# A change to a kernel

A Trainium2 kernel in raw Bass. Each change is traced through the code before it is run; then its result is given, and at the end why.

## The inputs

From the reference program:

~~~python
kernel_name = 'mk_adj_ffn_d2_adj_r2_2debf4'
~~~

The reference program's inputs, by name, type and shape:

~~~text
x: float32 [16, 512, 128]
adj: float32 [512, 512]
L0_gnn_W1: float32 [256, 128]
L0_gnn_b1: float32 [256]
L0_gnn_g1: float32 [256]
L0_gnn_be1: float32 [256]
L0_gnn_W2: float32 [128, 256]
L0_gnn_b2: float32 [128]
L0_gnn_g2: float32 [128]
L0_gnn_be2: float32 [128]
L0_ffn_Wg: float32 [8, 128]
L0_ffn_bg: float32 [8]
L0_ffn_W1: float32 [8, 512, 128]
L0_ffn_b1: float32 [8, 512]
L0_ffn_W2: float32 [8, 128, 512]
L0_ffn_b2: float32 [8, 128]
L1_gnn_Wg0: float32 [128, 128]
L1_gnn_bg0: float32 [128]
L1_gnn_Wg1: float32 [128, 128]
L1_gnn_bg1: float32 [128]
L1_gnn_Wih: float32 [4, 512, 128]
L1_gnn_Whh: float32 [4, 512, 128]
L1_gnn_bih: float32 [4, 512]
L1_gnn_bhh: float32 [4, 512]
L1_ffn_Wr: float32 [128, 8]
L1_ffn_br: float32 [8]
L1_ffn_W1: float32 [8, 128, 256]
L1_ffn_b1: float32 [8, 256]
L1_ffn_W2: float32 [8, 256, 128]
L1_ffn_b2: float32 [8, 128]
L1_ffn_gamma: float32 [128]
L1_ffn_beta: float32 [128]
~~~

## The kernel

This version passes the check below. Parts that the changes do not touch are left out, as marked.

~~~python
from contextlib import ExitStack
import concourse.bass as bass
from concourse import mybir
F32 = mybir.dt.float32
F32R = mybir.dt.float32r
I32 = mybir.dt.int32
ALU = mybir.AluOpType
ACT = mybir.ActivationFunctionType
AX = mybir.AxisListType
P = 128
B, S, D = 16, 512, 128
T = B
N = S
# ... lines 14 to 17 left out
E = 8
FH = 512
FJ = FH // P
GH = 256
GJ = GH // P
EW = 2 * GH
# ... lines 24 to 35 left out
def staggered(eng, n, parts):
    edge = max(2, -(-max(lag for _, lag in parts) // 2) * 2)
    for t in range(edge):
        for fn, lag in parts:
            if t >= lag:
                fn(t - lag, (t - lag) % 2)
    with eng.Fori(edge // 2, n // 2) as i:
        for u in range(2):
            for fn, lag in parts:
                fn(i * 2 + (u - lag), (u - lag) % 2)
    for t in range(n, n + max(lag for _, lag in parts)):
        for fn, lag in parts:
            if t - lag < n:
                fn(t - lag, (t - lag) % 2)
# ... lines 50 to 72 left out
class Norm:
    def __init__(self, nc, ctx, name, ps, ident, epst):
        self.nc, self.ps, self.ident, self.epst = nc, ps, ident, epst
        def sb(n, s):
            return ctx.enter_context(nc.sbuf_tensor(f"{name}_{n}", s, F32))
        def sem(n):
            return ctx.semaphore(nc, f"{name}_{n}")
# ... lines 80 to 94 left out
        self.normed = sem("normed")
        self.back = sem("back")
        self.out_free = sem("out_free")
    def turn(self, pe):
        def fn(t, u):
            pe.wait_ge(self.src_ready, t + 3)
            pe.wait_ge(self.normed, t + 1)
            for k in range(K):
                ins = pe.transpose(self.ps[u][:, k * P:(k + 1) * P],
                                   self.src[:, u, k * P:(k + 1) * P], self.ident[:, :])
            ins.then_inc(self.turned, 1)
        return fn
    def turn_back(self, pe):
        def fn(t, u):
            pe.wait_ge(self.normed, t + 3)
            pe.wait_ge(self.out_free, t + 1)
            for k in range(K):
                ins = pe.transpose(self.ps[2 + u][:, k * P:(k + 1) * P], self.xt[:, u, k, :],
                                   self.ident[:, :])
            ins.then_inc(self.back, 1)
        return fn
    def moments(self, dve):
        def fn(t, u):
            dve.wait_ge(self.turned, t + 3)
            for k in range(K):
                ins = dve.bn_stats(self.stats[:, u, k, :], self.ps[u][:, k * P:(k + 1) * P])
            ins.then_inc(self.stats_done, 1)
            dve.wait_ge(self.stats_done, t + 1)
            dve.memset(self.gate[:, 0:1], 0.0)
            for k in range(K):
                ins = dve.bn_aggr(self.mv[:, u, k, :], self.stats[:, u, k, :])
            ins.then_inc(self.mv_done, 1)
        return fn
    def scales(self, dve):
        def fn(t, u):
            dve.wait_ge(self.sd_done, t + 1)
            dve.reciprocal(self.rs[:, u, :], self.sd[:, u, :]).then_inc(self.rs_done, 1)
            dve.wait_ge(self.rs_done, t + 1)
            dve.scalar_tensor_tensor(self.nmr[:, u, :], self.mv[:, u, :, 0], -1.0, self.rs[:, u, :],
                                     ALU.mult, ALU.mult).then_inc(self.nmr_done, 1)
        return fn
    def deviations(self, act):
        def fn(t, u):
            act.wait_ge(self.mv_done, t + 1)
            act.activation(self.sd[:, u, :], self.mv[:, u, :, 1], ACT.Sqrt,
                           bias=self.epst[:, 0:1]).then_inc(self.sd_done, 1)
        return fn
    def scale(self, act):
        def fn(t, u):
            act.wait_ge(self.nmr_done, t + 1)
            act.wait_ge(self.back, t + 1)
            for k in range(K):
                ins = act.activation(self.xt[:, u, k, :], self.ps[u][:, k * P:(k + 1) * P],
                                     ACT.Identity, bias=self.nmr[:, u, k:k + 1],
                                     scale=self.rs[:, u, k:k + 1])
            ins.then_inc(self.normed, 1)
        return fn
# ... lines 152 to 155 left out
def prepare(nc, ps, d, res):
    with Stage() as ctx:
        def sb(n, s, dt=F32):
            return ctx.enter_context(nc.sbuf_tensor(f"p_{n}", s, dt))
        def sem(n):
            return ctx.semaphore(nc, f"p_{n}")
        anat = sb("anat", [P, K, N])
        at = sb("at", [P, K, N])
        raw = sb("raw", [P, H1 + C1 * P])
# ... lines 165 to 179 left out
        cst, idn, ain, win, vin = (sem(n) for n in ("cst", "idn", "ain", "win", "vin"))
# ... lines 181 to 197 left out
        def _(sp):
# ... lines 199 to 203 left out
            sp.dma_start(raw[:], d["gw"]).then_inc(win, 16)
# ... lines 205 to 215 left out
        def _(dve):
# ... lines 217 to 225 left out
            for k in range(K):
                for m in (anat, at):
                    blk = m[:, k, k * P:(k + 1) * P]
                    dve.tensor_tensor(blk, blk, ident[:, :], ALU.add).then_inc(plus, 1)
            dve.wait_ge(plus, 2 * K)
            dve.tensor_reduce(rsum[:, :], anat[:], AX.X, ALU.add).then_inc(sums, 1)
            dve.tensor_reduce(csum[:, :], at[:], AX.X, ALU.add).then_inc(sums, 1)
# ... lines 233 to 236 left out
            dve.tensor_reduce(dia[:, :], scr[:], AX.X, ALU.add).then_inc(sums, 1)
            dve.tensor_tensor(deg1[:, :], rsum[:, :], csum[:, :], ALU.add).then_inc(sums, 1)
            dve.wait_ge(sums, 4 + K)
            dve.tensor_tensor(deg[:, :], deg1[:, :], dia[:, :], ALU.subtract).then_inc(degs, 1)
# ... lines 241 to 250 left out
            for k in range(K):
                dve.wait_ge(hi, k + 1)
                dve.tensor_tensor(res.ahL[:, k, :], ahat[:, k, :], res.ahH[:, k, :].bitcast(F32),
                                  ALU.subtract).then_inc(lo, 1)
            dve.wait_ge(hi, K + 1)
            dve.tensor_tensor(res.gwL[:], raw[:], res.gwH[:].bitcast(F32), ALU.subtract).then_inc(lo, 1)
# ... lines 257 to 263 left out
        def _(act):
# ... lines 265 to 269 left out
            act.wait_ge(win, 16)
            act.activation(res.gwH[:], raw[:], ACT.Copy).then_inc(hi, 1)
# ... lines 272 to 282 left out
def three(pe, out, hi, lo, rhi, rlo, start, stop):
    pe.matmul(out, lo, rhi, start=start, stop=False)
    pe.matmul(out, hi, rlo, start=False, stop=False)
    return pe.matmul(out, hi, rhi, start=False, stop=stop)
def first_graph(nc, ps, res, Y1, d):
    with Stage() as ctx:
        def sb(n, s, dt=F32):
            return ctx.enter_context(nc.sbuf_tensor(f"b_{n}", s, dt))
        def sem(n):
            return ctx.semaphore(nc, f"b_{n}")
        xn = sb("xn", [P, 2, K, P])
        xH = sb("xH", [P, 2, K, P], F32R)
        xL = sb("xL", [P, 2, K, P], F32R)
        gH = sb("gH", [P, 2, N], F32R)
        gL = sb("gL", [P, 2, N], F32R)
        normed, xh, xl = sem("normed"), sem("xh"), sem("xl")
# ... lines 299 to 306 left out
        def _(act):
            act.sem_inc(gh, 2)
            act.sem_inc(yev, 2)
            def norm(t, u):
                act.wait_ge(xl, t + 1)
                for k in range(K):
                    ins = act.activation(xn[:, u, k, :], res.xt[:, bass.ds(t * K + k, 1), :],
                                         ACT.Identity, bias=res.nmr0[:, bass.ds(t * K + k, 1)],
                                         scale=res.rs0[:, bass.ds(t * K + k, 1)])
                ins.then_inc(normed, 1)
                act.wait_ge(normed, t + 1)
                act.wait_ge(agg, t + 1)
                act.activation(xH[:, u], xn[:, u], ACT.Copy).then_inc(xh, 1)
# ... lines 320 to 323 left out
            def evac(t, u):
# ... lines 325 to 331 left out
        def _(dve):
            dve.sem_inc(xl, 2)
            dve.sem_inc(gl, 2)
            def x_lo(t, u):
                dve.wait_ge(xh, t + 1)
                dve.wait_ge(agg, t + 1)
                dve.tensor_tensor(xL[:, u], xn[:, u], xH[:, u].bitcast(F32), ALU.subtract).then_inc(xl, 1)
            def agg_lo(t, u):
                dve.wait_ge(gh, t + 3)
                dve.wait_ge(y, t + 1)
                dve.tensor_tensor(gL[:, u, :], ps[u][:, :], gH[:, u, :].bitcast(F32),
                                  ALU.subtract).then_inc(gl, 1)
# ... lines 344 to 350 left out
        def _(pe):
            pe.sem_inc(agg, 2)
            pe.sem_inc(y, 2)
            def aggregate(t, u):
                pe.wait_ge(xl, t + 3)
# ... lines 356 to 368 left out
def batch_norm_scales(dve, act, sems, stats, c_n, mv, sd, rs, s, t, gamma, beta, epst, role):
    aggd, sdd, rsd, sdone, tmp, ready = sems
    if role == "dve":
# ... lines 372 to 380 left out
        dve.tensor_tensor(t[:, :], beta, rs[:, :], ALU.subtract).then_inc(ready, 1)
# ... lines 382 to 384 left out
def second_graph(nc, ps, res, Y1, Y2):
    with Stage() as ctx:
        def sb(n, s, dt=F32):
            return ctx.enter_context(nc.sbuf_tensor(f"c_{n}", s, dt))
        def sem(n):
            return ctx.semaphore(nc, f"c_{n}")
# ... lines 391 to 393 left out
        hH = sb("hH", [P, 2, C1, N], F32R)
        hL = sb("hL", [P, 2, C1, N], F32R)
# ... lines 396 to 399 left out
        def _(act):
# ... lines 401 to 404 left out
            def hidden(t, u):
                act.wait_ge(hl, t + 1)
                for c in range(C1):
                    ins = act.activation(h[:, u, c, :], Y1[:, c, cols(t)], ACT.Relu,
                                         bias=t1[:, c:c + 1], scale=s1[:, c:c + 1])
                ins.then_inc(hf, 1)
            def evac(t, u):
# ... lines 412 to 414 left out
            staggered(act, B, [(hidden, 0), (evac, 2)])
        @block.vector
        def _(dve):
# ... lines 418 to 420 left out
            def parts(t, u):
                dve.wait_ge(hf, t + 1)
                dve.wait_ge(y, t + 1)
                dve.tensor_copy(hH[:, u], h[:, u]).then_inc(hh, 1)
                dve.wait_ge(hh, t + 1)
                dve.tensor_tensor(hL[:, u], h[:, u], hH[:, u].bitcast(F32), ALU.subtract).then_inc(hl, 1)
            def stats(t, u):
                dve.wait_ge(yev, t + 3)
                dve.bn_stats(res.st2[:, 0, bass.ds(t, 1), :], Y2[:, cols(t)]).then_inc(sts, 1)
            staggered(dve, B, [(parts, 0), (stats, 2)])
        @block.tensor
        def _(pe):
            pe.sem_inc(y, 2)
            def project(t, u):
                pe.wait_ge(hl, t + 3)
                pe.wait_ge(yev, t + 1)
                for c in range(C1):
                    o = H1 + c * P
                    ins = three(pe, ps[u][:, :], res.gwH[:, o:o + P], res.gwL[:, o:o + P],
                                hH[:, u, c, :], hL[:, u, c, :], c == 0, c == C1 - 1)
                ins.then_inc(y, 1)
            staggered(pe, B, [(project, 0)])
def gate_stage(nc, ps, res, Y, fwH, fwL, d, scratch):
    with Stage() as ctx:
        def sb(n, s, dt=F32):
            return ctx.enter_context(nc.sbuf_tensor(f"d_{n}", s, dt))
        def sem(n):
            return ctx.semaphore(nc, f"d_{n}")
        ln = Norm(nc, ctx, "dln", ps, res.ident, res.epst)
# ... lines 450 to 454 left out
        raw = sb("raw", [P, 2, N])
        bg = sb("bg", [P, E])
        rank = sb("rank", [P, E])
        G = B * K
        sc, eq, o1, o2 = (sb(n, [P, G, E]) for n in ("sc", "eq", "o1", "o2"))
        m1, m2, mx, ex, den, p1, p2 = (sb(n, [P, G]) for n in ("m1", "m2", "mx", "ex", "den", "p1", "p2"))
        ct = sb("ct", [P, N])
        bn = [sem(n) for n in ("bn_aggr", "bn_sd", "bn_rs", "bn_s", "bn_ms", "bn_ready")]
        tmpd, xgd, xnd, gated, copied, win, gin, whi, wlo, rk = (sem(n) for n in (
            "tmpd", "xgd", "xnd", "gated", "copied", "win", "gin", "whi", "wlo", "rk"))
# ... lines 465 to 468 left out
        def _(sp):
            sp.dma_start(wg[:], d["wg"]).then_inc(gin, 16)
            sp.dma_start(bg[:], d["bg"][0].partition_broadcast(P)).then_inc(gin, 16)
            for t in range(pieces):
                if t >= 2:
                    sp.wait_ge(wlo, t - 1)
                sp.dma_start(raw[:, t % 2, :], d["fw"][:, t * N:(t + 1) * N]).then_inc(win, 16)
                sp.wait_ge(win, 16 * (t + 1))
# ... lines 477 to 481 left out
        def _(pool):
# ... lines 483 to 488 left out
            def weights(t, u):
                pool.wait_ge(whi, t + 1)
                pool.tensor_tensor(fwL[:, cols(t)], raw[:, u, :], fwH[:, cols(t)].bitcast(F32),
                                   ALU.subtract).then_inc(wlo, 1)
            staggered(pool, B, [(keep_x, 1), (weights, 1)])
        @block.scalar
        def _(act):
            act.sem_inc(ln.normed, 2)
            act.sem_inc(ln.out_free, 2)
            batch_norm_scales(None, act, bn, res.st2, 1, mv, sd, rs, s2, t2, None, None, res.epst, "act")
            act.wait_ge(bn[5], 1)
            def normed(t, u):
                act.wait_ge(ln.src_ready, t + 1)
                act.activation(tmp[:, u, :], Y[:, cols(t)], ACT.Identity, bias=t2[:, 0:1],
                               scale=s2[:, 0:1]).then_inc(tmpd, 1)
            def evac(t, u):
                ln.wait_out(act, t)
# ... lines 506 to 512 stand in the diff
            act.activation(ct[:, :], ps[5][:, :], ACT.Copy).then_inc(ctev, 1)
        @block.vector
        def _(dve):
            dve.sem_inc(ln.src_ready, 2)
            dve.sem_inc(xnd, 2)
            batch_norm_scales(dve, None, bn, res.st2, 1, mv, sd, rs, s2, t2, res.cols("gg2"),
                              res.cols("gbe2"), res.epst, "dve")
            def add(t, u):
                dve.wait_ge(tmpd, t + 1)
                ln.wait_src(dve, t)
                dve.wait_ge(copied, t + 1)
                dve.tensor_tensor(ln.src[:, u, :], tmp[:, u, :], res.X[:, cols(t)],
                                  ALU.add).then_inc(ln.src_ready, 1)
            def weights_hi(t, u):
                dve.wait_ge(win, t * 16 + 16)
                dve.tensor_copy(fwH[:, cols(t)], raw[:, u, :]).then_inc(whi, 1)
            def store(t, u):
                dve.wait_ge(ln.out_free, t + 3)
                dve.tensor_copy(Y[:, cols(t)], xg[:, u, :]).then_inc(xnd, 1)
            staggered(dve, B, [(add, 1), (store, 4), (ln.scales(dve), 3), (weights_hi, 1),
                               (ln.moments(dve), 2)])
            done = [0]
            def then(ins):
                ins.then_inc(step, 1)
                done[0] += 1
                dve.wait_ge(step, done[0])
            def wide(a):
                return a.unsqueeze(2).to_broadcast([P, G, E])
            def over(a):
                return a.unsqueeze(1).to_broadcast([P, G, E])
            dve.wait_ge(gin, 32)
            dve.wait_ge(rk, E)
            dve.wait_ge(gated, B + 2)
            then(dve.tensor_tensor(sc[:], ps[4][:].rearrange("p (g e) -> p g e", e=E), over(bg[:]), ALU.add))
            then(dve.tensor_reduce(m1[:], sc[:], AX.X, ALU.max))
            then(dve.tensor_tensor(eq[:], sc[:], wide(m1[:]), ALU.is_equal))
# ... lines 549 to 551 left out
            then(dve.scalar_tensor_tensor(sc[:], o1[:], -BIG, sc[:], ALU.mult, ALU.add))
            then(dve.tensor_reduce(m2[:], sc[:], AX.X, ALU.max))
            then(dve.tensor_tensor(eq[:], sc[:], wide(m2[:]), ALU.is_equal))
            then(dve.tensor_tensor(eq[:], eq[:], over(rank[:]), ALU.mult))
            then(dve.tensor_tensor(den[:], m2[:], m1[:], ALU.subtract))
# ... lines 557 to 559 left out
            then(dve.tensor_scalar(den[:], ex[:], 1.0, None, ALU.add))
# ... lines 561 to 564 left out
            then(dve.tensor_tensor(sc[:], o1[:], o2[:], ALU.add))
        @block.tensor
        def _(pe):
# ... lines 568 to 571 left out
            def gate(t, u):
                pe.wait_ge(ln.out_free, t + 3)
                for k in range(K):
                    ins = pe.matmul(ps[4][:, bass.ds((t * K + k) * E, E)], xg[:, u, k * P:(k + 1) * P],
                                    wg[:, :], start=True, stop=True)
                ins.then_inc(gated, 1)
            staggered(pe, B, [(ln.turn_back(pe), 3), (ln.turn(pe), 1), (gate, 5)])
# ... lines 579 to 583 left out
def experts(nc, ps, res, Y, fwH, fwL, scratch):
    Q = E * FJ
    R = 4
    with Stage() as ctx:
        def sb(n, s, dt=F32):
            return ctx.enter_context(nc.sbuf_tensor(f"e_{n}", s, dt))
        def sem(n):
            return ctx.semaphore(nc, f"e_{n}")
        xH, xL = sb("xH", [P, 2, N], F32R), sb("xL", [P, 2, N], F32R)
        hf = sb("hf", [P, 2, N])
        hH, hL = sb("hH", [P, R, N], F32R), sb("hL", [P, R, N], F32R)
# ... lines 595 to 597 left out
        xh, xl = sem("x_high"), sem("x_low")
        m1, m2 = sem("hidden_sums"), sem("hidden_used")
        hfd, hha, hhd, lod = sem("hidden"), sem("high_act"), sem("high_dve"), sem("low")
# ... lines 601 to 604 left out
        def _(sp):
            def load(t):
                sp.dma_start(cb[:, bass.ds(t % 2, 1)].rearrange("p o k e n -> p (o k e n)"),
                             cdram[bass.ds(t * K, K), :].rearrange("a m -> (a m)").partition_broadcast(P))\
                    .then_inc(cbl, 16)
                sp.wait_ge(cbl, t * 16 + 16)
            for t in range(B):
                if t >= 2:
                    sp.wait_ge(yrd, (t - 1) * E + 2)
                load(t)
        @block.gpsimd
        def _(pool):
            pool.sem_inc(xadd, 2)
            with pool.Fori(0, B) as t:
                for e in range(1, E):
# ... lines 620 to 624 left out
                    pool.tensor_tensor(acc[:, :], tmp[:, 0, :] if e == 1 else acc[:, :], tmp[:, e % 2, :],
                                       ALU.add).then_inc(xadd, 1)
        @block.scalar
        def _(act):
            act.sem_inc(hfd, R)
            act.sem_inc(hha, FJ - 1)
            with act.Fori(0, B) as t:
                for q in range(Q):
                    c = t * Q + q
                    e, j = q // FJ, q % FJ
                    act.wait_ge(m1, c + 1)
# ... lines 636 to 639 left out
                    if j < FJ - 1:
                        act.wait_ge(m2, c + 1)
# ... lines 642 to 644 left out
        def _(dve):
# ... lines 646 to 648 left out
            def split_x(t):
                dve.tensor_copy(xH[:, bass.ds(t % 2, 1), :], Y[:, cols(t)].unsqueeze(1)).then_inc(xh, 1)
                dve.wait_ge(xh, t + 1)
                dve.tensor_tensor(xL[:, bass.ds(t % 2, 1), :], Y[:, cols(t)].unsqueeze(1),
                                  xH[:, bass.ds(t % 2, 1), :].bitcast(F32), ALU.subtract).then_inc(xl, 1)
            def weigh(t, e):
                dve.wait_ge(m2, t * Q + (e * FJ + FJ + R))
                dve.wait_ge(cbl, t * 16 + 16)
                dve.wait_ge(xadd, t * (E - 1) + (1, 2, 3, 3, 4, 5, 6, 7)[e])
                dve.scalar_tensor_tensor(tmp[:, e % 2, :].rearrange("p (k n) -> p k n", n=P),
# ... lines 659 to 661 left out
                                         ALU.add, ALU.mult).then_inc(yrd, 1)
# ... lines 663 to 666 left out
            def body(t, first=False, last=False):
                for q in range(Q):
# ... lines 669 to 671 left out
                    dve.wait_ge(m2, c + 1)
                    if j == FJ - 1:
                        dve.tensor_copy(hH[:, q % R, :], hf[:, q % 2, :]).then_inc(hhd, 1)
# ... lines 675 to 677 left out
                    dve.tensor_tensor(hL[:, q % R, :], hf[:, q % 2, :], hH[:, q % R, :].bitcast(F32),
                                      ALU.subtract).then_inc(lod, 1)
# ... lines 680 to 683 left out
                    if q == Q // 2 and not last:
                        if not first:
                            dve.wait_ge(m1, t * Q)
# ... lines 687 to 695 left out
        def _(pe):
            pe.sem_inc(m2, R)
            def first(t, q):
                c = t * Q + q
                if q == 0:
                    pe.wait_ge(xl, t + 1)
# ... lines 702 to 707 left out
                three(pe, ps[q % R][:, :].unsqueeze(1), fwH[:, w], fwL[:, w], *x, True, True).then_inc(m1, 1)
            def second(t, q):
# ... lines 710 to 716 left out
                ins.then_inc(m2, 1)
# ... lines 718 to 729 left out
def third_graph(nc, ps, res, d):
    with Stage() as ctx:
        def sb(n, s, dt=F32):
            return ctx.enter_context(nc.sbuf_tensor(f"f_{n}", s, dt))
        def sem(n):
            return ctx.semaphore(nc, f"f_{n}")
        ln = Norm(nc, ctx, "fln", ps, res.ident, res.epst)
        raw = sb("raw", [P, K, N])
# ... lines 738 to 741 left out
        xH, xL = sb("xH", [P, 2, N], F32R), sb("xL", [P, 2, N], F32R)
# ... lines 743 to 745 left out
        hH, hL = sb("hH", [P, 2, N], F32R), sb("hL", [P, 2, N], F32R)
        ain, gin, lin, wh, wl, lwh, lwl, bias = (sem(n) for n in (
            "adj_in", "graph_in", "lstm_in", "w_high", "w_low", "lstm_high", "lstm_low", "bias"))
        xh, hh, hl = sem("x_high"), sem("h_high"), sem("h_low")
# ... lines 750 to 758 left out
        def _(sp):
            sp.dma_start(raw[:], d["adjT"]).then_inc(ain, 16)
# ... lines 761 to 763 left out
            for t in range(pieces):
                if t < K:
                    sp.wait_ge(wl, t + 1)
                else:
                    sp.wait_ge(lwl, t - K + 1)
                sp.dma_start(raw[:, t % K, :], d["lw"][:, t * N:(t + 1) * N]).then_inc(lin, 16)
                sp.wait_ge(lin, 16 * (t + 1))
        @block.gpsimd
        def _(pool):
# ... lines 773 to 776 left out
            def weights(t):
                pool.wait_ge(lin, 16 * (t + 1))
                pool.tensor_copy(res.lwH[:, t * N:(t + 1) * N], raw[:, t % K, :]).then_inc(lwh, 1)
                pool.wait_ge(lwh, t + 1)
                pool.tensor_tensor(res.lwL[:, t * N:(t + 1) * N], raw[:, t % K, :],
                                   res.lwH[:, t * N:(t + 1) * N].bitcast(F32), ALU.subtract).then_inc(lwl, 1)
# ... lines 783 to 786 left out
        def _(act):
            act.sem_inc(ln.normed, 2)
            act.wait_ge(ain, 16)
            for k in range(K):
                act.activation(aH[:, k, :], raw[:, k, :], ACT.Copy).then_inc(wh, 1)
            act.wait_ge(gin, 48)
            act.activation(gH[:], graw[:], ACT.Copy).then_inc(wh, 1)
            def x_hi(t, u):
                ln.wait_out(act, t)
                act.wait_ge(za[0], t + 1)
                act.activation(xH[:, u, :], ps[2 + u][:, :], ACT.Copy).then_inc(xh, 1)
            def z_hi(y):
                def fn(t, u):
                    act.wait_ge(zfd[y], t + 2)
                    act.wait_ge(ab[y], t + 1)
                    act.activation(zH[y][:, u, :], zf[y][:, :], ACT.Copy).then_inc(zh[y], 1)
                return fn
            def h_hi(t, u):
                act.wait_ge(ab[0], t + 3)
                act.wait_ge(za[1], t + 1)
                act.activation(hH[:, u, :], ps[5][:, :], ACT.Relu).then_inc(hh, 1)
# ... lines 808 to 813 left out
        def _(dve):
# ... lines 815 to 820 left out
            for k in range(K):
                dve.wait_ge(wh, k + 1)
                dve.tensor_tensor(aL[:, k, :], raw[:, k, :], aH[:, k, :].bitcast(F32),
                                  ALU.subtract).then_inc(wl, 1)
            dve.wait_ge(wh, K + 1)
            dve.tensor_tensor(gL[:], graw[:], gH[:].bitcast(F32), ALU.subtract).then_inc(wl, 1)
            dve.tensor_tensor(res.lb[:, :], res.cols("bih"), res.cols("bhh"), ALU.add).then_inc(bias, 1)
            def x_lo(t, u):
                dve.wait_ge(xh, t + 1)
                dve.wait_ge(za[0], t + 1)
                dve.tensor_tensor(xL[:, u, :], ps[2 + u][:, :], xH[:, u, :].bitcast(F32),
                                  ALU.subtract).then_inc(ln.out_free, 1)
            def z(y):
                def fn(t, u):
                    dve.wait_ge(za[y], t + 3)
                    dve.wait_ge(zl[y], t + 1)
                    dve.tensor_tensor(zf[y][:, :].rearrange("p (k n) -> p k n", n=P),
                                      ps[4 + 2 * y][:, :].rearrange("p (k n) -> p k n", n=P),
                                      gb[:, y, :].unsqueeze(1).to_broadcast([P, K, P]),
                                      ALU.add).then_inc(zfd[y], 1)
                return fn
            def z_lo(y):
                def fn(t, u):
                    dve.wait_ge(zh[y], t + 1)
                    dve.tensor_tensor(zL[y][:, u, :], zf[y][:, :], zH[y][:, u, :].bitcast(F32),
                                      ALU.subtract).then_inc(zl[y], 1)
                return fn
            def h_lo(t, u):
                dve.wait_ge(hh, t + 1)
                dve.scalar_tensor_tensor(hL[:, u, :], ps[5][:, :], 0.0, hH[:, u, :].bitcast(F32),
                                         ALU.max, ALU.subtract).then_inc(hl, 1)
            def out_lo(t, u):
                dve.wait_ge(oh, t + 1)
                dve.scalar_tensor_tensor(res.HL[:, cols(t)], ps[7][:, :], 0.0,
                                         res.HH[:, cols(t)].bitcast(F32), ALU.max,
                                         ALU.subtract).then_inc(ol, 1)
# ... lines 857 to 859 left out
        def _(pe):
            for s in (ln.turned, ln.back, za[0], za[1], ab[0], ab[1]):
                pe.sem_inc(s, 2)
            pe.wait_ge(wl, K + 1)
            def project(y):
                def fn(t, u):
                    if y == 0:
                        pe.wait_ge(ln.out_free, t + 3)
                    else:
                        pe.wait_ge(hl, t + 2)
                    pe.wait_ge(zfd[y], t + 1)
                    for k in range(K):
                        h, lo = ((xH, xL), (hH, hL))[y]
                        ins = three(pe, ps[4 + 2 * y][:, k * P:(k + 1) * P], h[:, u, k * P:(k + 1) * P],
                                    lo[:, u, k * P:(k + 1) * P], gH[:, y, :], gL[:, y, :], True, True)
                    ins.then_inc(za[y], 1)
                return fn
            def aggregate(y):
                def fn(t, u):
                    pe.wait_ge(zl[y], t + 2)
                    pe.wait_ge((hl, ol)[y], t + 1)
                    for k in range(K):
                        w = slice(k * P, (k + 1) * P)
                        ins = three(pe, ps[5 + 2 * y][:, :], zH[y][:, u, w], zL[y][:, u, w], aH[:, k, :],
                                    aL[:, k, :], k == 0, k == K - 1)
                    ins.then_inc(ab[y], 1)
# ... lines 886 to 895 left out
        self.before = before
        self.recur_before = recur_before
        self.after = before + groups * len(self.units)
# ... lines 899 to 910 left out
def lstms(nc, ps, res):
    R = 4
    with Stage() as ctx:
        def sb(n, s, dt=F32):
            return ctx.enter_context(nc.sbuf_tensor(f"g_{n}", s, dt))
        def sem(n):
            return ctx.semaphore(nc, f"g_{n}")
# ... lines 918 to 943 left out
        def _(pe):
            def emit(w, g):
                for i, (s, c) in enumerate(w.units):
# ... lines 947 to 958 left out
                    xh, xl = w.tokens(res.HH, g, c, s), w.tokens(res.HL, g, c, s)
# ... lines 960 to 998 left out
        def _(dve):
            dve.sem_inc(outd, R)
            def update(w, g, i):
# ... lines 1002 to 1015 left out
                dve.tensor_tensor(C[:, c, 0:n], IG[:, u, 0:n], C[:, c, 0:n], ALU.add).then_inc(cell, 1)
            def output(w, g, i):
# ... lines 1018 to 1029 left out
                dve.tensor_tensor(lo, w.shaped(hf[:, u, 0:n]), hi.bitcast(F32),
                                  ALU.subtract).then_inc(outd, 1)
# ... lines 1032 to 1038 left out
def routing(nc, ps, res, XN, d, rt):
    with Stage() as ctx:
        def sb(n, s, dt=F32):
            return ctx.enter_context(nc.sbuf_tensor(f"h_{n}", s, dt))
        def sem(n):
            return ctx.semaphore(nc, f"h_{n}")
        ln = Norm(nc, ctx, "hln", ps, res.ident, res.epst)
# ... lines 1046 to 1050 left out
        names = ("logit", "ex", "rw", "ratio", "over", "scale", "z", "ex2", "w2", "eq", "o1", "o2", "masked",
                 "dense", "idx")
        a = {n: sb(n, [B, E]) for n in names}
        col = {n: sb(n, [B, 1]) for n in ("m", "nm", "den", "rden", "m1", "m2", "x1", "x2", "e2", "p1", "p2",
# ... lines 1055 to 1058 left out
        hb1 = sb("hb1", [E, GH])
        hsum, copied, win, rk, xs = (sem(n) for n in ("hsum", "copied", "in", "rank", "x_sums"))
# ... lines 1061 to 1063 left out
        def _(sp):
            sp.dma_start(wr[:], d["wr"]).then_inc(win, 16)
            sp.dma_start(br[:], d["br"][0].partition_broadcast(B)).then_inc(win, 16)
            sp.dma_start(b2[:], d["hb2"]).then_inc(win, 16)
            sp.dma_start(hb1[:], d["hb1"]).then_inc(win, 16)
            sp.wait_ge(win, 64)
        @block.gpsimd
        def _(pool):
# ... lines 1072 to 1077 left out
                pool.tensor_copy(res.X[:, cols(t)], ln.src[:, u, :]).then_inc(copied, 1)
            staggered(pool, B, [(keep_x, 0)])
        @block.scalar
        def _(act):
            act.sem_inc(ln.normed, 2)
            act.sem_inc(ln.out_free, 2)
            def evac(t, u):
# ... lines 1085 to 1091 stand in the diff
            act.activation(a["ex2"][:, :], a["z"][:, :], ACT.Exp, bias=col["nm"][:, 0:1]).then_inc(acts, 1)
            act.wait_ge(step, 27)
            act.activation(col["e2"][:, :], col["dd"][:, :], ACT.Exp).then_inc(acts, 1)
        @block.vector
        def _(dve):
            dve.sem_inc(ln.src_ready, 2)
            def add(t, u):
                dve.tensor_tensor(hs[:, u, :], res.HH[:, cols(t)].bitcast(F32),
                                  res.HL[:, cols(t)].bitcast(F32), ALU.add).then_inc(hsum, 1)
                dve.wait_ge(hsum, t + 1)
                ln.wait_src(dve, t)
# ... lines 1103 to 1109 stand in the diff
                done[0] += 1
                dve.wait_ge(step, done[0])
            def wide(v):
                return v[:, 0:1].to_broadcast([B, E])
            def tt(o, x, y, op):
                then(dve.tensor_tensor(o, x, y, op))
            dve.wait_ge(win, 64)
            dve.wait_ge(rk, E + 1)
            dve.wait_ge(mm, 1)
            then(dve.scalar_tensor_tensor(a["logit"][:], ps[0][0:B, 0:E], 1.0 / S, br[:, :], ALU.mult, ALU.add))
# ... lines 1120 to 1122 left out
            then(dve.tensor_reduce(col["den"][:], a["ex"][:], AX.X, ALU.add))
# ... lines 1124 to 1126 left out
            then(dve.tensor_scalar(a["scale"][:], ps[1][0:B, 0:E], float(S), None, ALU.mult))
            then(dve.reciprocal(a["ratio"][:], a["scale"][:]))
            then(dve.tensor_scalar(a["over"][:], a["scale"][:], CAP, None, ALU.is_gt))
            then(dve.tensor_scalar(a["ratio"][:], a["ratio"][:], CAP, -1.0, ALU.mult, ALU.add))
            tt(a["ratio"][:], a["ratio"][:], a["over"][:], ALU.mult)
            then(dve.scalar_tensor_tensor(a["z"][:], a["ratio"][:], 1.0, a["rw"][:], ALU.add, ALU.mult))
# ... lines 1133 to 1135 left out
            then(dve.tensor_reduce(col["den"][:], a["ex2"][:], AX.X, ALU.add))
            then(dve.reciprocal(col["rden"][:], col["den"][:]))
            tt(a["w2"][:], a["ex2"][:], wide(col["rden"]), ALU.mult)
            then(dve.tensor_reduce(col["m1"][:], a["w2"][:], AX.X, ALU.max))
            tt(a["eq"][:], a["w2"][:], wide(col["m1"]), ALU.is_equal)
# ... lines 1141 to 1143 left out
            then(dve.scalar_tensor_tensor(a["masked"][:], a["o1"][:], -BIG, a["w2"][:], ALU.mult, ALU.add))
            then(dve.tensor_reduce(col["m2"][:], a["masked"][:], AX.X, ALU.max))
            tt(a["eq"][:], a["masked"][:], wide(col["m2"]), ALU.is_equal)
            tt(a["eq"][:], a["eq"][:], rank[:, :], ALU.mult)
            tt(col["dd"][:], col["m2"][:], col["m1"][:], ALU.subtract)
# ... lines 1149 to 1151 left out
            then(dve.tensor_scalar(col["den"][:], col["e2"][:], 1.0, None, ALU.add))
# ... lines 1153 to 1156 left out
            tt(a["dense"][:], a["eq"][:], a["masked"][:], ALU.add)
            then(dve.tensor_scalar(col["i1"][:], col["x1"][:], -1.0, float(E), ALU.mult, ALU.add))
            then(dve.tensor_scalar(col["i2"][:], col["x2"][:], -1.0, float(E), ALU.mult, ALU.add))
# ... lines 1160 to 1162 left out
            then(dve.tensor_copy(rt.index[:, :], ps[2][0:1, 0:2 * B]))
            then(dve.tensor_copy(rt.weight[:].rearrange("p x b -> p (x b)"), ps[3][:, 0:2 * B]))
            then(dve.tensor_copy(denseT[:].rearrange("e x b -> e (x b)"), ps[4][0:E, 0:3 * B]))
            dve.wait_ge(mm, 4)
            then(dve.tensor_copy(rt.bias2[:, :], ps[5][:, 0:B]))
            for x in range(2):
                then(dve.tensor_copy(rt.bias1[:, x * GJ:(x + 1) * GJ].rearrange("p f b -> p (f b)"),
                                     ps[6][:, x * GJ * B:(x + 1) * GJ * B]))
        @block.tensor
        def _(pe):
            pe.sem_inc(ln.turned, 2)
            pe.sem_inc(ln.back, 2)
            staggered(pe, B, [(ln.turn_back(pe), 2), (ln.turn(pe), 0)])
            pe.wait_ge(win, 64)
# ... lines 1177 to 1193 left out
                    pe.matmul(ps[6][:, o:o + B], hb1[:, f * P:(f + 1) * P], denseT[:, x, :],
                              start=True, stop=True)
            pe.matmul(ps[5][:, 0:B], b2[:, :], denseT[:, 2, :], start=True, stop=True).then_inc(mm, 1)
def chosen_experts(nc, ps, res, XN, d, rt):
    F = 2 * GJ
    with Stage() as ctx:
        def sb(n, s, dt=F32):
            return ctx.enter_context(nc.sbuf_tensor(f"i_{n}", s, dt))
        def sem(n):
            return ctx.semaphore(nc, f"i_{n}")
        raw = sb("raw", [P, 2, 2, EW])
        wH, wL = sb("wH", [P, 2, 2, EW], F32R), sb("wL", [P, 2, 2, EW], F32R)
        xH, xL = sb("xH", [P, 2, N], F32R), sb("xL", [P, 2, N], F32R)
        hf = sb("hf", [P, F, N])
        hH, hL = sb("hH", [P, F, N], F32R), sb("hL", [P, F, N], F32R)
        b1 = sb("b1", [P, 2, F])
        b1d = sem("hidden_bias")
        win = [sem("weights_even"), sem("weights_odd")]
        scaled, wh, wl, xh, xl = (sem(n) for n in ("scaled", "w_high", "w_low", "x_high", "x_low"))
        m1, m2, hfd, hhd, lod, outd = (sem(n) for n in ("hidden_sums", "hidden_used", "hidden", "h_high",
                                                        "h_low", "out"))
        block = ctx.block(nc)
        @block.sync
        def _(sp):
            def load(t, u, n):
                for x in range(2):
                    e = sp.value_load(rt.index[0:1, bass.ds(x * B + t, 1)], min_val=0, max_val=E - 1)
                    sp.dma_start(raw[:, u, x, :], d["hw"][bass.ds(e, 1)].rearrange("o p n -> (o p) n"))\
                        .then_inc(win[u], 16)
            for t in range(B):
                if t >= 2:
                    sp.wait_ge(wl, t - 1)
                load(t, t % 2, t // 2)
        @block.gpsimd
        def _(pool):
            def low(t, u):
                pool.wait_ge(wh, t + 1)
                pool.tensor_tensor(wL[:, u], raw[:, u], wH[:, u].bitcast(F32), ALU.subtract).then_inc(wl, 1)
            staggered(pool, B, [(low, 0)])
        @block.scalar
        def _(act):
            def hidden(t, u):
                act.wait_ge(b1d, t + 1)
                for q in range(F):
                    act.wait_ge(m1, t * F + (q + 1))
                    act.wait_ge(lod, t * F + (q + 1))
                    act.activation(hf[:, q, :], ps[q][:, :], ACT.Gelu, bias=b1[:, u, q:q + 1])\
                        .then_inc(hfd, 1)
                    act.wait_ge(m2, t * F + (q + 1))
                    act.activation(hH[:, q, :], ps[q][:, :], ACT.Gelu, bias=b1[:, u, q:q + 1])\
                        .then_inc(hhd, 1)
            staggered(act, B, [(hidden, 1)])
        @block.vector
        def _(dve):
            dve.sem_inc(lod, F)
            dve.sem_inc(outd, 2)
            def weights(t, u):
                dve.wait_ge(win[u], t * 16 + (32 - 16 * u))
                for x in range(2):
                    w2 = raw[:, u, x, GH:EW]
                    ins = dve.tensor_scalar(w2, w2, rt.weight[:, x, bass.ds(t, 1)], None, ALU.mult)
                ins.then_inc(scaled, 1)
                dve.wait_ge(m2, t * F + 1)
                dve.tensor_copy(b1[:, u, :], rt.bias1[:, :, bass.ds(t, 1)].rearrange("p q o -> p (q o)"))\
                    .then_inc(b1d, 1)
                dve.wait_ge(scaled, t + 1)
                dve.tensor_copy(wH[:, u], raw[:, u]).then_inc(wh, 1)
            def x_parts(t, u):
                dve.wait_ge(m2, t * F + 1)
                dve.tensor_copy(xH[:, u, :], XN[:, cols(t)]).then_inc(xh, 1)
                dve.wait_ge(xh, t + 1)
                dve.tensor_tensor(xL[:, u, :], XN[:, cols(t)], xH[:, u, :].bitcast(F32),
                                  ALU.subtract).then_inc(xl, 1)
            def low(first):
                def fn(t, u):
                    for q in range(first, first + 2):
                        dve.wait_ge(hfd, t * F + (q + 1))
                        dve.wait_ge(hhd, t * F + (q + 1))
                        dve.wait_ge(m2, t * F + (q + 1))
                        dve.tensor_tensor(hL[:, q, :], hf[:, q, :], hH[:, q, :].bitcast(F32),
                                          ALU.subtract).then_inc(lod, 1)
                return fn
            def add(t, u):
# ... lines 1277 to 1283 stand in the diff
            def first(q):
                def fn(t, u):
                    x, f = q // GJ, q % GJ
                    if q == 0:
                        pe.wait_ge(wl, t + 1)
                        pe.wait_ge(xl, t + 1)
                    pe.wait_ge(lod, t * F + (q + 1))
                    w = slice(f * P, (f + 1) * P)
                    three(pe, ps[q][:, :], wH[:, u, x, w], wL[:, u, x, w], xH[:, u, :], xL[:, u, :],
                          True, True).then_inc(m1, 1)
                return fn
            def second(q):
                def fn(t, u):
                    x, f = q // GJ, q % GJ
                    pe.wait_ge(lod, t * F + (q + 1 + F))
                    w = slice(GH + f * P, GH + (f + 1) * P)
                    three(pe, ps[4 + u][:, :], wH[:, u, x, w], wL[:, u, x, w], hH[:, q, :], hL[:, q, :],
                          q == 0, q == F - 1).then_inc(m2, 1)
                return fn
            staggered(pe, B, [(first(0), 1), (second(2), 2), (first(1), 1), (second(3), 2),
                              (first(2), 1), (second(0), 1), (first(3), 1), (second(1), 1)])
def final_norm(nc, ps, res, XN, out):
    with Stage() as ctx:
        def sb(n, s, dt=F32):
            return ctx.enter_context(nc.sbuf_tensor(f"j_{n}", s, dt))
        def sem(n):
            return ctx.semaphore(nc, f"j_{n}")
        ln = Norm(nc, ctx, "jln", ps, res.ident, res.epst)
# ... lines 1312 to 1323 left out
        def _(pool):
# ... lines 1325 to 1328 left out
            staggered(pool, B, [(take, 0)])
        @block.scalar
        def _(act):
            act.sem_inc(ln.normed, 2)
            act.sem_inc(ln.out_free, 2)
            def affine(t, u):
                ln.wait_out(act, t)
# ... lines 1336 to 1342 stand in the diff
            def add(t, u):
# ... lines 1344 to 1350 stand in the diff
            pe.sem_inc(ln.back, 2)
            staggered(pe, B, [(ln.turn_back(pe), 2), (ln.turn(pe), 0)])
class Resident:
    def col(self, name, i):
        a = VEC[name][0] + i
        return self.vec[:, a:a + 1]
    def cols(self, name):
        a, b = VEC[name]
        return self.vec[:, a:b]
def build(nc, d, out):
    with ExitStack() as ctx:
        def keep(c, name, shape, dt=F32):
            return c.enter_context(nc.sbuf_tensor(name, shape, dt))
        ps = [ctx.enter_context(nc.psum_tensor(f"bank{i}", [P, N], F32)) for i in range(8)]
# ... lines 1365 to 1399 left out
        rt = Resident()
        rt.index = keep(ctx, "index", [1, 2 * B], I32)
        rt.weight = keep(ctx, "weight", [P, 2, B])
        rt.bias1 = keep(ctx, "bias1", [P, 2 * GJ, B])
        rt.bias2 = keep(ctx, "bias2", [P, B])
        routing(nc, ps, res, XN, d, rt)
        chosen_experts(nc, ps, res, XN, d, rt)
        final_norm(nc, ps, res, XN, out)
def _layouts(i):
# ... lines 1409 to 1411 left out
    a = {
# ... lines 1413 to 1429 left out
        "hw": c(np.concatenate([i["L1_ffn_W1"].reshape(E, P, GH),
                                i["L1_ffn_W2"].reshape(E, GJ, P, P).transpose(0, 2, 1, 3).reshape(E, P, GH)], 2)),
# ... lines 1432 to 1458 left out
~~~

## The check

Each version is built for the chip and then run in the instruction-level simulator with its race detector on. The run must end, and the outputs must be finite and agree with the reference within bounds. A version can fail by a data race, a semaphore race, a deadlock, NaN or inf, wrong values, a read of memory that it has not written, or a refusal by the build. The simulator fills memory that was never written with NaN and refuses most reads of bytes that still belong to an earlier tile. The race detector takes semaphore waits and drains, with what follows from them, as order. Queue order serves between TensorE's matmuls and transposes, except in the row-tile case below; on another engine it does not order a compute instruction's write after an earlier compute instruction's read, whatever the distance. It also counts as data races, when nothing orders them, two engines on one PSUM bank and 32-partition quadrant, reads included; two matmuls from different row tiles of one tiling mode into one bank and quadrant; and two Pool instructions in which different Q7 cores both read or both write the same 16 partitions, the cores being counted from each operand's start partition. A wait on an engine's compute instruction covers its earlier compute instructions. Most reads of SBUF or PSUM bytes last written under another tensor's name are refused, padding included.

## Change 1, to the kernel above

~~~diff
--- before.py
+++ after.py
@@ -506,7 +506,7 @@
                 act.wait_ge(gated, t + 1)
                 act.wait_ge(xnd, t + 1)
                 act.activation(xg[:, u, :], ps[2 + u][:, :], ACT.Copy).then_inc(ln.out_free, 1)
-            staggered(act, B, [(evac, 4), (normed, 0), (ln.scale(act), 3), (ln.deviations(act), 2)])
+            staggered(act, B, [(ln.scale(act), 3), (normed, 0), (evac, 4), (ln.deviations(act), 2)])
             act.wait_ge(step, 11)
             act.activation(ex[:, :], den[:, :], ACT.Exp).then_inc(exd, 1)
             act.wait_ge(ctd, 1)
@@ -1085,7 +1085,7 @@
                 ln.wait_out(act, t)
                 act.activation(XN[:, cols(t)], ps[2 + u][:, :], ACT.Copy,
                                accum_out=xsum[:, bass.ds(t, 1)]).then_inc(ln.out_free, 1)
-            staggered(act, B, [(evac, 3), (ln.scale(act), 2), (ln.deviations(act), 1)])
+            staggered(act, B, [(ln.scale(act), 2), (evac, 3), (ln.deviations(act), 1)])
             act.wait_ge(step, 3)
             act.activation(a["ex"][:, :], a["logit"][:, :], ACT.Exp, bias=col["nm"][:, 0:1]).then_inc(acts, 1)
             act.wait_ge(step, 14)
@@ -1103,7 +1103,7 @@
                 dve.wait_ge(copied, t + 1)
                 dve.tensor_tensor(ln.src[:, u, :], hs[:, u, :], res.X[:, cols(t)],
                                   ALU.add).then_inc(ln.src_ready, 1)
-            staggered(dve, B, [(add, 0), (ln.scales(dve), 2), (ln.moments(dve), 1)])
+            staggered(dve, B, [(ln.scales(dve), 2), (add, 0), (ln.moments(dve), 1)])
             done = [0]
             def then(ins):
                 ins.then_inc(step, 1)
@@ -1277,7 +1277,7 @@
                 dve.wait_ge(m2, t * F + 2 * F)
                 dve.scalar_tensor_tensor(XN[:, cols(t)], ps[4 + u][:, :], rt.bias2[:, bass.ds(t, 1)],
                                          XN[:, cols(t)], ALU.add, ALU.add).then_inc(outd, 1)
-            staggered(dve, B, [(low(0), 1), (x_parts, 0), (weights, 0), (low(2), 1), (add, 2)])
+            staggered(dve, B, [(low(0), 1), (add, 2), (weights, 0), (low(2), 1), (x_parts, 0)])
         @block.tensor
         def _(pe):
             pe.sem_inc(m2, F)
@@ -1336,7 +1336,7 @@
                 act.wait_ge(addd, t + 1)
                 act.activation(z[:, u, :], ps[2 + u][:, :], ACT.Identity, bias=res.col("beta", 0),
                                scale=res.col("gamma", 0)).then_inc(ln.out_free, 1)
-            staggered(act, B, [(affine, 3), (ln.scale(act), 2), (ln.deviations(act), 1)])
+            staggered(act, B, [(ln.scale(act), 2), (affine, 3), (ln.deviations(act), 1)])
         @block.vector
         def _(dve):
             dve.sem_inc(addd, 2)
@@ -1344,7 +1344,7 @@
                 dve.wait_ge(ln.out_free, t + 3)
                 dve.wait_ge(stored, t * 16 + 16)
                 dve.tensor_tensor(o[:, u, :], z[:, u, :], res.X[:, cols(t)], ALU.add).then_inc(addd, 1)
-            staggered(dve, B, [(add, 4), (ln.scales(dve), 2), (ln.moments(dve), 1)])
+            staggered(dve, B, [(ln.scales(dve), 2), (add, 4), (ln.moments(dve), 1)])
         @block.tensor
         def _(pe):
             pe.sem_inc(ln.turned, 2)
~~~

### Trace

1. Hunks in order.
 - gate_stage scalar: `evac` (lag 4) and `ln.scale` (lag 3) swap places; touches ps[0..3], xt, xg, sems nmr_done, back, normed, out_free, gated, xnd.
 - routing scalar: `evac` (3) and `ln.scale` (2) swap; ps[u], ps[2+u], XN, xsum.
 - routing vector: `ln.scales` moves ahead of `add`; rs, nmr, hs, src.
 - chosen_experts vector: `add` (2) and `x_parts` (0) swap; XN, ps[4+u], xH, xL, sems m2, xh, xl.
 - final_norm scalar: `affine` (3) and `ln.scale` (2) swap; ps[u], ps[2+u], z.
 - final_norm vector: `ln.scales` moves ahead of `add` (4); rs, nmr, o, z.
 Lags, shapes and buffers are unchanged.

2. gate_stage, scalar queue. Both list maxima stay 4, so edge = 4 and t = 0..3 are unrolled. Trip T is now scale(T-3), normed(T), evac(T-4), deviations(T-2). Before, evac(T-4) led the trip.

3. What does scale need? `act.wait_ge(self.nmr_done, t + 1)`, fed by `ln.scales` on the vector queue through `.then_inc(self.nmr_done, 1)`. The vector list is unchanged: add(T-1), store(T-4), scales(T-3), weights_hi(T-1), moments(T-2). So store(T-4) stands before scales(T-3) in the same trip. Does store depend on evac? `dve.wait_ge(ln.out_free, t + 3)` with `act.sem_inc(ln.out_free, 2)`: store(t) needs t+1 increments from evac, that is, evac(t) itself.

4. Run it by hand.
 - Trip 3: vector does add(2), scales(0), weights_hi(2), moments(1); nmr_done = 1. Scalar does scale(0), normed(3), deviations(1). PE trip 3 can do turn_back(0), since normed reaches 3 and out_free is 2, at least 1.
 - Trip 4, vector: add(3) needs tmpd 4, given by normed(3). Then store(0) waits out_free >= 3; its value is 2.
 - Trip 4, scalar: scale(1) waits nmr_done >= 2; its value is 1. The increment comes from scales(1), behind store(0). The increment that store(0) needs comes from evac(0), which now stands behind scale(1) and normed(4).
 Each queue holds what the other waits for.

5. Could an initial increment break this circle? The printed starts of the scalar and vector bodies raise only normed, out_free, src_ready and xnd. PE lines 568-571 and pool lines 483-488 are left out; a head start on nmr_done there would let scale read an unfinished nmr, and the fully printed PE start in routing raises only turned and back. Another out_free increment would undo the count of turn_back and store. Both scalar and vector are in-order queues in the Trainium skill's account of engine queues (strict FIFO), so neither steps past its wait. In the old order evac(0) ran first in trip 4, needing only turn_back(0), and freed store(0). The cycle is real.

6. routing. Scalar trip T: scale(T-2), evac(T-3), deviations(T-1). Vector: scales(T-2), add(T), moments(T-1). scales(2-2=0) at T=2 needs sd_done 1, from deviations(0) in scalar trip 1. No vector function printed here waits for out_free. turn_back(T-2) wants `out_free` >= T-1, so evac(T-4), one trip earlier. turn(T) overwrites ps[u] after normed >= T+1, which is scale(T-2). `wait_src` and `wait_out` bodies are unseen, but no return edge from evac(T-3) to scales(T-2) appears.

7. chosen_experts. In trip T, add(T-2) waits m2 >= 4(T-2)+8, with 4 preset: second(3) of token T-2. At T=2 that is m2 >= 8. Ahead of it on PE in trip 2 stand first(0) and first(1) of token 1 and second(2) of token 0; wl 2, xl 2 and lod up to 8 come from vector trips 0 and 1 and from pool. No block. weights(2) and x_parts(2) want m2 >= 9, second(0) of token 1, which needs lod >= 9: low(0) of token 1, first in the trip. Last trip 17 holds add(15) alone.
 Does second(0) of token 2 overwrite ps[4] during add(0)? Its `pe.wait_ge(lod, t * F + (q + 1 + F))` is met by low(0) of token 2, after add(0) on the vector queue. XN: x_parts(0) reads precede xl, PE, then m2, so that write is ordered too.

8. final_norm. add(T-4) wants affine(T-4), scalar trip T-1, while scales(T-2) is ahead of it. affine(T-3) wants `addd` >= T-2, preset 2, so add(T-5). No circle: here the store-like part lags one further than affine.

9. Weighing: only gate_stage closes a circle, met at trip 4 on every schedule, scalar at nmr_done 2 and vector at out_free 3. No race found elsewhere. The forecast is a deadlock in gate_stage, before the later stages run.

Verdict before the run: it deadlocks (chance of passing: 3 in 100).

### Result

The version deadlocked.

~~~text
DeadlockException: Deadlock detected!
simulate(): machine quiescent with 5 timeline(s) still parked — deadlock:
  Core 0: DVE waits for ACT, ACT waits for DVE.
  The program has branches, so an instruction said to be still to come may never run.
  Core 0: DVE is stuck at I-9312 (FusedRegOps, just before kernel.py:531): dln_out_free (Sem154) is 2 and must be >= 3. ACT I-1197 (Activation, kernel.py:508) would add 1, but comes 11 instructions after I-1175, where ACT is stuck; 5 more instructions would add to it.
  Core 0: ACT is stuck at I-1175 (EventSemaphore, just before kernel.py:147): dln_nmr_done (Sem151) is 1 and must be >= 2. DVE I-1357 (TensorScalarPtr, kernel.py:133) would add 1, but comes 4 instructions after I-9312, where DVE is stuck; 4 more instructions would add to it.
  Core 0: PL is stuck at I-9304 (FusedRegOps, just before kernel.py:491): d_whi (Sem168) is 3 and must be >= 4. DVE I-1363 (TensorCopy, kernel.py:528) would add 1, but comes 7 instructions after I-9312, where DVE is stuck; 2 more instructions would add to it.
  Core 0: PE is stuck at I-1547 (EventSemaphore, just before kernel.py:112): dln_normed (Sem152) is 3 and must be >= 4. ACT I-1179 (Activation, kernel.py:147) would add 1, but comes 4 instructions after I-1175, where ACT is stuck; 4 more instructions would add to it.
  Core 0: SP is stuck at I-1041 (DMACopy, kernel.py:475): d_wlo (Sem169) is 3 and must be >= 4. PL I-1111 (TensorTensor, kernel.py:491) adds 1 on each pass of its loop, and PL is stuck in that loop at I-9304; 2 more instructions would add to it.
~~~

## Trying a fix

Step 4 found it: DVE stuck at dln_out_free 2 of 3 is `store(0)`, ACT at dln_nmr_done 1 of 2 is `scale(1)`; PE, PL and SP wait behind them. `scales(1)` must precede `store(0)`; reordering the vector list supplies that and keeps `ln.scale` first on scalar.

~~~diff
--- before.py
+++ after.py
@@ -530,5 +530,5 @@
                 dve.wait_ge(ln.out_free, t + 3)
                 dve.tensor_copy(Y[:, cols(t)], xg[:, u, :]).then_inc(xnd, 1)
-            staggered(dve, B, [(add, 1), (store, 4), (ln.scales(dve), 3), (weights_hi, 1),
+            staggered(dve, B, [(add, 1), (ln.scales(dve), 3), (store, 4), (weights_hi, 1),
                                (ln.moments(dve), 2)])
             done = [0]
~~~

In trip T, `scales(T-3)` needs only `deviations(T-3)` from scalar trip T-1, so it releases `scale(T-3)`; `evac(T-4)` then frees `store(T-4)`, and `moments(T-2)` follows. The `sd_done` wait still orders the `rs` and `nmr` overwrites after `scale(T-5)`. Lags, counts and buffers stay. The risk is a fault in the later reordered stages, which have not run yet; their printed waits show no circle. Chance of passing: 90 in 100.

The patched version passed the check.

The pass bears out the cause: one swap in the vector list lets all five engines finish with the scalar reorder kept, though it was not run on a chip. It cures the circle with no wait added and gives up only the old place of `store` ahead of `ln.scales`. The forecast's "needs only" covers the waits inside `scales`; `add(T-1)` still stands ahead of it. The other hunks passed together, none alone.

## Why change 1 failed

The deciding rule is that an engine takes its waits in queue order: the Trainium skill's PSUM page calls the ScalarE and VectorE queues strict FIFO. The vector list had `store` ahead of `ln.scales` in the passing kernel too. What protected it there was `(evac, 4)` leading the scalar trip, so the release for `store` came before `ln.scale` waited. A chip would hang on the same waits (not run).

The trace in hindsight. The forecast was right, and steps 3 and 4 decided it. Step 5 could only infer that the left-out PE and Pool lines hold no further preset; the message settles that, since both semaphores hold only the counts traced. Steps 6 to 8 found no circle and no race in the later stages. The failing run stopped too early to test them; the patched version ran them in their new orders and passed. That includes `wait_src` and `wait_out`, whose bodies step 6 left unseen.

To carry over. When parts of a software pipeline are reordered on one engine, write one steady trip of every queue that shares a semaphore with it side by side. Check that no chain of waits, through however many queues, leads back to an increment queued behind its first wait.
